# A change to a kernel

A Trainium2 kernel in Tile for eight cores. Each change is traced through the code before it is run; then its result is given, and at the end why.

## The inputs

From the reference program:

~~~python
kernel_name = 'mk_recurrent_d1_jaxref_r4_7fabcd'
_drawn_inputs = setup_float32
def setup_float32(seed: int=0):
    np.random.seed(seed)
    _w = jnp.asarray
    def _L0_attn_setup():
        import jax, jax.numpy as jnp
        import numpy as np
        B, S, D = (4, 512, 256)
        SCALE = 1.0 / np.sqrt(D)
        key = jax.random.key(0)
        k1, k2, k3 = jax.random.split(key, 3)
        x = jax.random.normal(k1, (B, S, D), dtype=jnp.float32)
        bound = 1.0 / np.sqrt(D)
        W_qk = jax.random.uniform(k2, (D, D), minval=-bound, maxval=bound, dtype=jnp.float32)
        W_v = jax.random.uniform(k3, (D, D), minval=-bound, maxval=bound, dtype=jnp.float32)
        alibi_slope = jnp.full((1,), 0.5, dtype=jnp.float32)
        return {'x': x, 'W_qk': W_qk, 'W_v': W_v, 'alibi_slope': alibi_slope}
    _L0_attn_in = _L0_attn_setup()
    def _L0_ffn_setup():
        import math
        import jax, jax.numpy as jnp
        import numpy as np
        B, S, D, F, E = (8, 512, 256, 1024, 8)
        CAPACITY_FACTOR = 1.0
        key = jax.random.key(0)
        k1, k2, k3, k4 = jax.random.split(key, 4)
        x = jax.random.normal(k1, (B, S, D), dtype=jnp.float32)
        Wr = jax.random.normal(k2, (D, E), dtype=jnp.float32) * (1.0 / math.sqrt(D))
        W1 = jax.random.normal(k3, (E, D, F), dtype=jnp.float32) * (1.0 / math.sqrt(D))
        W2 = jax.random.normal(k4, (E, F, D), dtype=jnp.float32) * (1.0 / math.sqrt(F))
        return {'x': x, 'Wr': Wr, 'W1': W1, 'W2': W2}
    _L0_ffn_in = _L0_ffn_setup()
    _d = {'L0_attn_x': _L0_attn_in['x'], 'L0_attn_W_qk': _L0_attn_in['W_qk'], 'L0_attn_W_v': _L0_attn_in['W_v'], 'L0_attn_alibi_slope': _L0_attn_in['alibi_slope'], 'L0_ffn_Wr': _L0_ffn_in['Wr'], 'L0_ffn_W1': _L0_ffn_in['W1'], 'L0_ffn_W2': _L0_ffn_in['W2']}
    _x0 = _d['L0_attn_x']
    _d['L0_attn_x'] = jax.random.normal(jax.random.fold_in(jax.random.key(0), 1), (2, 2048, 256), dtype=_x0.dtype)
    del _x0
    return _d
def setup_float32(seed=0):
    import zlib
    import numpy as np
    out = dict(_drawn_inputs(seed))
    spreads = {}
    factors = {'L0_attn_W_qk': 3.262}
    for name, (base, spread) in spreads.items():
        noise = np.random.default_rng([zlib.crc32(name.encode()), seed]).standard_normal(out[name].shape)
        drawn = base * np.exp(spread * noise) if base else spread * noise
        out[name] = jnp.asarray(drawn.astype(out[name].dtype))
    for name, factor in factors.items():
        out[name] = (out[name] * factor).astype(out[name].dtype)
    return out
def setup_inputs():
    return {k: jnp.asarray(v).astype(jnp.bfloat16) for k, v in setup_float32(0).items()}
~~~

## The kernel

This version passes the check below.

~~~python
import numpy as np
import concourse.bass as bass
from concourse import mybir
from concourse.libnrt import PhysicalAddress
from concourse.replica_groups import logical_to_physical_core_id, get_dma_mask_from_physical
BF = mybir.dt.bfloat16
F32 = mybir.dt.float32
I32 = mybir.dt.int32
ALU = mybir.AluOpType
ACT = mybir.ActivationFunctionType
AX = mybir.AxisListType
ENG = mybir.EngineType
D = 256
F = 1024
E = 8
CAP = 512
EPS = 1e-5
PHASES = (0, 1, 2, 3)
BANKS = {'b': 3, 't': 2, 'm': 2}
DIRECT = (2, 3)
def input_shard_spec():
    ax = ("core_a", "core_b", "hbm")
    return {"L0_ffn_W1": (ax, None, None), "L0_ffn_W2": (ax, None, None)}
def _percore():
    t = np.zeros((8, 37), np.float32)
    for c in range(8):
        t[c, 0] = c - 8
        t[c, 1] = -128 * (c % 4)
        t[c, 2] = c // 4
        t[c, 3:7] = [16 * (c // 4) + 4 * j + c % 4 for j in range(4)]
        t[c, 7] = 128 * (c % 4)
        t[c, 36] = -128.0 * (c % 4) * 2.0 ** 100
        t[c, 8:12] = [128 * ((c + s) % 4) for s in range(4)]
        for s in range(1, 4):
            t[c, 12 + 8 * (s - 1) + 4 * (c // 4) + (c + s) % 4] = 1.0
    return t
ORDER = """
13v 9t 15v 39g 17v 10s 19v k1 11t 16v 14v 20v 127v 41g 40s 43v 12v 42s 18v 44v k3 21t 122t 22s 25v 26v 23s 86v 123s 27v 24v 28v 77v 29g 75s 31g 76v
74v 126v 128v k5 78t 87v 92v 80t 88s 124g 45v 79s 93v 46v 81s 47v 96g 95v k1 48t 49t 50v 103s 94v 109g 84t 52v 51v 116s 53v 108g 99t 97t 102v 85s 54t
100v 117g 55t 110s 56v 98v 82t 115g 58v 101s 57v 113t 59v 62v 111t 60g 83s 70v 63v 66v 112s 71v k1 201t 67v 125v 114s 64g 89v 188t 202v 106t 104t 189v
107s 68g 129t 105s 222t 90v 130v 140v 190v 131t 141v 72g 191s 203t 223v 142t 220t 152v 261s 143v 153v 194t 204v 154t 146t 221v 164s 144t 147s 155v
218t 165v 176v 145s 195v 158t 219v 177s 156t 159s 132v 205v 224v 166t 91v 192v 148t 157v 225s 167v 193v 168t 149v 133v 170t 206s 150g 134v 169v 178t
160t 179v 135v 136v 137v 171s 226v 138v 207v 139v 208v 227v 180t 161s 172t 162g 181s 182t 173s 120t 174g 183s 118t 121v 241t 119v 184t 242v 239t 185s
237t 186g 240v 243t 238v 196t 209t 244v 211t 210s 197t 212v 198s 245v 228t 262g 246s 213t 229v 199t 214t 273g 200v 230t 215v 232t 231v 216t 284g 233v
253t 217s 247v 265v 249t 254v 264s 234t 250v 296g 266v 275s 251t 276v 267v 255t 252v 235t 256v 277v 286s 257t 248v 236s 278v 287v 298s 288t 259v 258t
289v 299v 290v 300v 260s 301t 302v 303v
"""
class _Plan:
    def __init__(self):
        self.ops, self.writer, self.readers = [], {}, {}
    def __call__(self, engs, fn, r="", w="", dur=0.0, pre=0.0, lat=0.0, ps=None, bias=0.0):
        if isinstance(engs, str):
            engs = {engs: dur}
        r, w = r.split(), w.split()
        i = len(self.ops)
        deps = sorted({p for k in r for p in self.writer[k]})
        self.ops.append(dict(i=i, engs=engs, fn=fn, deps=deps, pre=pre, lat=lat, ps=ps, bias=bias, r=r, w=w))
        for k in r:
            self.readers.setdefault(k, []).append(i)
        for k in w:
            self.writer.setdefault(k, []).append(i)
            if k in ("rxq", "stq"):
                self.writer[k] = [i]
        return i
def kernel(tc, ins, outs):
    nc = tc.nc
    x, out = ins["L0_attn_x"], outs[0]
    xf = x[:, :, :].rearrange("b s d -> (b s) d")
    of = out[:, :, :].rearrange("b s d -> (b s) d")
    pid = nc.sync.partition_id()
    pcore = nc.inline_tensor(_percore(), name="pcore_tab")
    with (
        tc.sbuf_pool(name="sb", bufs=1) as sb,
        tc.tile_pool(name="dr", bufs=1, space=bass.MemoryType.DRAM) as dr,
        tc.psum_pool(name="pb", bufs=BANKS["b"]) as pb,
        tc.psum_pool(name="pt", bufs=BANKS["t"]) as pt,
        tc.psum_pool(name="pm", bufs=BANKS["m"]) as pm,
        tc.psum_pool(name="pw", bufs=1) as pw,
    ):
        V, S, G, T = nc.vector, nc.scalar, nc.gpsimd, nc.tensor
        eng_of = {"v": V, "s": S, "g": G, "t": T}
        tiles = {}
        def new(name, shape, dtype=F32):
            tiles[name] = sb.tile(shape, dtype, name=name)
            return tiles[name]
        def bank(tag, name, shape, dtype=F32):
            tiles[name] = {"b": pb, "t": pt, "m": pm}[tag].tile(shape, dtype, name=name, tag=tag)
            return tiles[name]
        st_own, em_own = new("st_own", [128, 8]), new("em_own", [128, 4])
        st_all, em_all = new("st_all", [128, 8, 8]), new("em_all", [128, 8, 4])
        fin = [new(f"fin{j}", [128, 8, D], BF) for j in range(4)]
        gbuf = dr.tile([4, 8, 128, D], BF, name="gbuf")
        def iota(t, pattern, mul):
            G.iota(t[:], pattern=pattern, base=0, channel_multiplier=mul, allow_small_or_imprecise_dtypes=True)
        pmi = new("pmi", [128, 128])
        iota(pmi, [[1, 128]], -1)
        iota8 = new("iota8", [128, 8])
        G.iota(iota8[:], pattern=[[1, 8]], base=-8, channel_multiplier=0, allow_small_or_imprecise_dtypes=True)
        with tc.collective(
            replica_groups=[list(range(8))],
            shared_outs=[st_all[:], em_all[:], gbuf[:]] + [f[:] for f in fin],
            sems=10,
        ) as cc:
            sem_e, sem_s, sem_g, sem_f = cc.sems[0], cc.sems[1], cc.sems[2:6], cc.sems[6:10]
            with tc.manual_schedule(engines={ENG.PE, ENG.Activation, ENG.DVE, ENG.Pool}):
                xo = [new(f"xo{h}", [128, 2, D], BF) for h in range(2)]
                xown = [xo[j // 2][:, j % 2, :] for j in range(4)]
                xv = xf.rearrange("(b j k p) d -> b k p j d", b=2, j=4, k=4)
                bsel = pid // 4
                ksel = pid % 4
                wr = new("wr", [128, 2, E], BF)
                S.dma_start(out=wr[:], in_=ins["L0_ffn_Wr"][:, :].rearrange("(a p) e -> p a e", p=128))
                slb = new("slb", [128, 1], BF)
                S.dma_start(out=slb[:], in_=ins["L0_attn_alibi_slope"][:].unsqueeze(0).broadcast_to([128, 1]))
                for h in range(2):
                    nc.sync.dma_start(out=xo[h][:], in_=xv[bass.ds(bsel, 1), bass.ds(ksel, 1), :, 2 * h:2 * h + 2].rearrange("b k p j d -> (b k p) j d"))
                pc = new("pc", [128, 37])
                nc.sync.dma_start(out=pc[:], in_=pcore[bass.ds(pid, 1), :].broadcast_to([128, 37]))
                xk = [[new(f"xk{h}{s}", [128, 2, D], BF) for s in range(1, 4)] for h in range(2)]
                def load_keys(h, s):
                    return nc.sync.dma_start(out=xk[h][s - 1][:], in_=xv[bass.ds(bsel, 1), bass.ds((pid + s) % 4, 1), :, 2 * h:2 * h + 2].rearrange("b k p j d -> (b k p) j d"))
                wqk = new("wqk", [128, 2, D], BF)
                nc.sync.dma_start(out=wqk[:], in_=ins["L0_attn_W_qk"][:, :].rearrange("(a p) e -> p a e", p=128))
                for s in range(1, 4):
                    load_keys(0, s)
                wv = new("wv", [128, 2, D], BF)
                nc.sync.dma_start(out=wv[:], in_=ins["L0_attn_W_v"][:, :].rearrange("(a p) e -> p a e", p=128))
                load_keys(1, 1)
                w1 = [new(f"w1_{h}", [128, 2, 512], BF) for h in range(2)]
                w1s = ins["L0_ffn_W1"][0, :, :].rearrange("(a p) (h f) -> h p a f", p=128, h=2)
                w2 = new("w2", [128, 8, D], BF)
                warm = new("warm", [128, 512], BF)
                V.memset(warm[:], 0.0)
                wact = new("wact", [128, 2])
                V.memset(wact[:], 1.0)
                S.preload_act_table_set("natural_log_exp_and_others")
                wp = pw.tile([128, 512], F32, name="wp")
                def keep_clock(n):
                    for _ in range(n):
                        T.matmul(wp[:], lhsT=warm[:, 0:128], rhs=warm[:], start=True, stop=True)
                iota32 = new("iota32", [32, 1])
                iota(iota32, [[0, 1]], 1)
                offs = new("offs", [128, 4])
                iota(offs, [[-512, 4]], 0)
                sidx = new("sidx", [128, 4])
                iota(sidx, [[128, 4]], 1)
                iotas = new("iotas", [32, CAP])
                iota(iotas, [[1, CAP]], 0)
                negj = new("negj", [128, 128], BF)
                V.memset(negj[:], -1.0 / 256.0)
                epsb = new("epsb", [128, 1])
                V.memset(epsb[:], EPS)
                ones = new("ones", [128, 1], BF)
                V.memset(ones[:], 1.0)
                ones32 = new("ones32", [128, 128], BF)
                V.memset(ones32[:], 1.0)
                m33 = new("m33", [128, 33], BF)
                V.memset(m33[:, 0:1], 0.0)
                sc = new("sc", [128, 33], BF)
                V.memset(sc[:, 0:1], 0.0)
                gt = [new(f"gt{j}", [128, D], BF) for j in range(4)]
                for j in range(4):
                    V.memset(gt[j][:], 0.0)
                ident = new("ident", [128, 128], BF)
                V.tensor_scalar(out=ident[:], in0=pmi[:], scalar1=0.0, scalar2=None, op0=ALU.is_equal)
                cent = new("cent", [128, 128], BF)
                V.tensor_tensor(out=cent[:], in0=ident[:], in1=negj[:], op=ALU.add)
                tri = new("tri", [128, 128], BF)
                V.tensor_scalar(out=tri[:], in0=pmi[:], scalar1=0.0, scalar2=None, op0=ALU.is_ge)
                strict = new("strict", [128, 128], BF)
                V.tensor_scalar(out=strict[:], in0=pmi[:], scalar1=0.0, scalar2=None, op0=ALU.is_gt)
                tab = new("tab", [32, 130], BF)
                V.tensor_scalar(out=tab[:, 129:130], in0=iota32[:], scalar1=0.0, scalar2=None, op0=ALU.is_gt)
                def centered(dst_ps, w, blk):
                    for a in range(2):
                        T.matmul(dst_ps, lhsT=(cent if a == blk else negj)[:], rhs=w[:, a, :], start=(a == 0), stop=(a == 1))
                keep_clock(4)
                wrh = new("wrh", [128, 2, E], BF)
                wrl = new("wrl", [128, 2, E], BF)
                wrc = bank("m", "wrc", [128, 2, E])
                for a in range(2):
                    centered(wrc[:, a, :], wr, a)
                V.tensor_copy(wrh[:], wrc[:])
                V.tensor_tensor(out=wrl[:], in0=wrc[:], in1=wrh[:], op=ALU.subtract)
                keep_clock(3)
                slope = new("slope", [128, 1])
                V.tensor_copy(slope[:], slb[:])
                sloff = new("sloff", [128, 4])
                V.tensor_scalar(out=sloff[:], in0=offs[:], scalar1=slope[:], scalar2=None, op0=ALU.mult)
                op = _Plan()
                def released(key, at):
                    op("x" + key, None, w=key, dur=0.0, pre=0.0, lat=at)
                for k, at in (("xo0", 3.65), ("xo1", 4.05), ("pc", 4.25), ("wqk", 5.05), ("xk01", 5.4), ("xk02", 5.8), ("xk03", 6.2), ("wv", 6.6), ("xk11", 7.0)):
                    released(k, at)
                def affine(e, out_, in_, scale, bias_):
                    if e == "s":
                        S.activation(out=out_, in_=in_, func=ACT.Identity, scale=scale, bias=bias_)
                    else:
                        eng_of[e].tensor_scalar(out=out_, in0=in_, scalar1=scale, scalar2=bias_, op0=ALU.mult, op1=ALU.add)
                def copy(e, out_, in_):
                    if e == "s":
                        S.copy(out_, in_)
                    else:
                        eng_of[e].tensor_copy(out_, in_)
                def evac(src, dst, r, w, shape_view, engs):
                    op(engs, lambda e: copy(e, shape_view(dst), tiles[src][:]), r=r, w=w)
                def transposes(name, src, n, r):
                    def fn(e):
                        ps = bank("t", name, [128, n, 128], BF)
                        for t in range(n):
                            T.transpose(ps[:, t, :], src(t), ident[:])
                    op("t", fn, r=r, w=name, dur=(0.107 if name.startswith("xops") else 0.066) * n, ps=("t", name))
                EV = {"v": 0.33, "s": 0.48}
                xoT = [new(f"xoT{h}", [128, 2, 2, 128], BF) for h in range(2)]
                mvo = new("mvo", [128, 4, 2])
                def stats(t):
                    st = new(f"st{t}", [128, 6])
                    def a(e):
                        V.bn_stats(out=st[:], in_=xown[t])
                    def b(e):
                        V.bn_aggr(out=mvo[:, t, :], in_=st[:])
                    op("v", a, r=f"xo{t // 2}", w=f"st{t}", dur=0.34)
                    op("v", b, r=f"st{t}", w="mvo", dur=0.07)
                for h in range(2):
                    transposes(f"xops{h}", lambda i, h=h: xo[h][:, i % 2, (i // 2) * 128:(i // 2 + 1) * 128], 4, f"xo{h}")
                    op({"s": 0.48, "v": 0.33}, lambda e, h=h: copy(e, xoT[h][:].rearrange("p a t q -> p (a t) q"), tiles[f"xops{h}"][:]), r=f"xops{h}", w=f"xoT{h}")
                for t in range(4):
                    stats(t)
                def logits(e):
                    lg = bank("m", "lg", [128, 4, E])
                    for j in range(4):
                        for i in range(4):
                            T.matmul(lg[:, j, :], lhsT=xoT[j // 2][:, i // 2, j % 2, :], rhs=(wrh, wrl)[i % 2][:, i // 2, :], start=(i == 0), stop=(i == 3))
                op("t", logits, r="xoT0 xoT1", w="lg", dur=0.38, ps=("m", "lg"))
                rso, nbo = st_own[:, 0:4], st_own[:, 4:8]
                lnv = new("lnv", [128, 4])
                op("s", lambda e: S.activation(out=lnv[:], in_=mvo[:, :, 1], func=ACT.Ln, bias=epsb[:]), r="mvo", w="lnv", dur=0.19)
                op("s", lambda e: S.activation(out=rso, in_=lnv[:], func=ACT.Exp, scale=-0.5), r="lnv", w="rso", dur=0.1)
                op("v", lambda e: V.scalar_tensor_tensor(out=nbo, in0=mvo[:, :, 0], scalar=-1.0, in1=rso, op0=ALU.mult, op1=ALU.mult), r="rso mvo", w="nbo", dur=0.07)
                lmx = new("lmx", [128, 4])
                cand = new("cand", [128, 4, E])
                op("v", lambda e: V.tensor_reduce(out=lmx[:], in_=tiles["lg"][:], axis=AX.X, op=ALU.max), r="lg", w="lmx", dur=0.1)
                ceq = new("ceq", [128, 4, E])
                op("v", lambda e: V.tensor_tensor(out=ceq[:], in0=tiles["lg"][:], in1=lmx[:].unsqueeze(2).broadcast_to([128, 4, E]), op=ALU.is_equal), r="lg lmx", w="ceq", dur=0.1)
                def score_expert(e):
                    state["gate"] = V.tensor_tensor(out=cand[:], in0=ceq[:], in1=iota8[:].unsqueeze(1).broadcast_to([128, 4, E]), op=ALU.mult)
                op("v", score_expert, r="ceq", w="cand", dur=0.1)
                state = {}
                def argmax(e):
                    state["em"] = V.tensor_reduce(out=em_own[:], in_=cand[:], axis=AX.X, op=ALU.min)
                op("v", argmax, r="cand", w="em", dur=0.1)
                def share(e, all_, own, sem):
                    inc = cc.remote_dma_broadcast_einops(all_[:], own[:], remote_sem=sem, repeat="R p f -> S p R f")
                    cc.wait_inc(sem, inc, acquire=[all_[:]])
                def share_experts(e):
                    share(e, em_all, em_own, sem_e)
                    def after(dma):
                        tc.add_manual_dep(dma.ins, state["gate"].ins.name, mybir.DependencyInfo(mybir.DependencyClass.Sync, mybir.DependencyReason.DATA), reason="load behind the exchange")
                    for s in (2, 3):
                        after(load_keys(1, s))
                    for h in range(2):
                        after(nc.sync.dma_start(out=w1[h][:], in_=w1s[h]))
                    after(nc.sync.dma_start(out=w2[:], in_=ins["L0_ffn_W2"][0, :, :].rearrange("(a p) d -> p a d", p=128)))
                op("g", lambda e: share(e, st_all, st_own, sem_s), r="nbo rso", w="sents", dur=0.05)
                op("d", None, r="sents", w="exs", pre=0.25, dur=0.14, lat=0.25)
                op("g", share_experts, r="em sents", w="sent", dur=0.05)
                op("d", None, r="sent", w="ex", pre=0.25, dur=0.14, lat=0.25)
                op("ug", None, r="cand", w="ldok", dur=0.86)
                prev = "ldok ex"
                for k, t in (("xk12", 0.4), ("xk13", 0.4), ("w1_0", 0.8), ("w1_1", 0.8), ("w2", 1.6)):
                    op("d", None, r=prev, w=k, pre=-0.17 if k == "xk12" else -0.85, dur=t, lat=0.75)
                    prev = k
                rel = new("rel", [128, 512])
                op({"v": 0.6, "g": 0.99}, lambda e: eng_of[e].tensor_tensor(out=rel[:].rearrange("p (s q) -> p s q", s=4), in0=pmi[:].unsqueeze(1).broadcast_to([128, 4, 128]), in1=pc[:, 8:12].unsqueeze(2).broadcast_to([128, 4, 128]), op=ALU.add), r="pc", w="rel")
                bias = [new(f"bias{o}", [128, 512]) for o in range(4)]
                for o in range(1, 4):
                    op({"s": 0.71, "v": 0.46, "g": 0.75}, lambda e, o=o: affine(e, bias[o][:], rel[:], slope[:], sloff[:, o:o + 1]), r="rel", w=f"bias{o}")
                pen = new("pen", [128, 512])
                BIG = 2.0 ** 100
                def penalty(e):
                    if e == "s":
                        S.activation(out=pen[:], in_=rel[:], func=ACT.Relu, scale=BIG, bias=pc[:, 36:37])
                    else:
                        V.tensor_scalar(out=pen[:], in0=rel[:], scalar1=pc[:, 7:8], scalar2=BIG, op0=ALU.is_gt, op1=ALU.mult)
                op({"v": 0.4, "s": 0.71}, penalty, r="rel pc", w="pen")
                op("v", lambda e: V.scalar_tensor_tensor(out=bias[0][:], in0=rel[:], scalar=slope[:], in1=pen[:], op0=ALU.mult, op1=ALU.subtract), r="pen rel", w="bias0", dur=0.66)
                em_v = em_all[:].rearrange("p (b k) j -> p b j k", b=2)
                dm = new("dm", [128, 32], BF)
                op("v", lambda e: V.tensor_scalar(out=m33[:, 1:33].rearrange("p (b j k) -> p b j k", b=2, j=4), in0=em_v, scalar1=pc[:, 0:1], scalar2=None, op0=ALU.is_equal), r="ex pc", w="m", dur=0.15)
                op("v", lambda e: V.tensor_tensor_scan(out=sc[:, 1:33], data0=ones32[:, 0:32], data1=m33[:, 1:33], initial=0.0, op0=ALU.mult, op1=ALU.add), r="m", w="sc", dur=0.12)
                op("v", lambda e: V.tensor_tensor(out=dm[:], in0=m33[:, 1:33], in1=m33[:, 0:32], op=ALU.subtract), r="m", w="dm", dur=0.09)
                def first_slot(e):
                    T.matmul(bank("b", "bps", [32, 1])[:], lhsT=sc[:, 0:32], rhs=ones[:], start=True, stop=True)
                def column_table(e):
                    ct = bank("b", "ct", [32, 129])
                    T.matmul(ct[:, 128:129], lhsT=m33[:, 0:32], rhs=ones[:], start=True, stop=True)
                    T.matmul(ct[:, 0:128], lhsT=dm[:], rhs=tri[:], start=True, stop=True)
                op("t", first_slot, r="sc", w="bps", dur=0.04, ps=("b", "bps"))
                op("t", column_table, r="m dm", w="ct", dur=0.12, ps=("b", "ct"))
                bnd = new("bnd", [32, 1])
                op("v", lambda e: V.tensor_copy(bnd[:], tiles["bps"][:]), r="bps", w="bnd", dur=0.07)
                op({"s": 0.16, "v": 0.14}, lambda e: copy(e, tab[:, 0:129], tiles["ct"][:]), r="ct", w="tab")
                ge = [new(f"ge{h}", [32, w_], BF) for h, w_ in ((0, 128), (1, 384))]
                for h, sl, d in ((0, slice(0, 128), 0.2), (1, slice(128, 512), 0.33)):
                    op("v", lambda e, h=h, sl=sl: V.tensor_scalar(out=ge[h][:], in0=iotas[:, sl], scalar1=bnd[:, 0:1], scalar2=None, op0=ALU.is_ge), r="bnd", w=f"ge{h}", dur=d)
                dv = {}
                def slots_0(e):
                    dps = bank("b", "dps0", [128, 1, 130])
                    T.matmul(dps[:, 0, :], lhsT=ge[0][:], rhs=tab[:], start=True, stop=True)
                def slots_1(e):
                    dps = bank("b", "dps1", [128, 3, 130])
                    for t in range(3):
                        T.matmul(dps[:, t, :], lhsT=ge[1][:, t * 128:(t + 1) * 128], rhs=tab[:], start=True, stop=True)
                op("t", slots_0, r="ge0 tab", w="dps0", dur=0.12, ps=("b", "dps0"))
                op("t", slots_1, r="ge1 tab", w="dps1", dur=0.3, ps=("b", "dps1"))
                idx = [new(f"idx{t}", [128, 1], I32) for t in range(4)]
                xe = [new(f"xe{t}", [128, D], BF) for t in range(4)]
                th = [new(f"th{h}", [128, 1 + 2 * h]) for h in range(2)]
                for h in range(2):
                    op("v", lambda e, h=h: V.tensor_tensor(out=th[h][:], in0=sidx[:, h:1 + 3 * h], in1=tiles[f"dps{h}"][:, :, 128], op=ALU.subtract), r=f"dps{h}", w=f"th{h}", dur=0.07)
                for t in range(4):
                    h, i = min(t, 1), max(t - 1, 0)
                    cnt, junk = new(f"cnt{t}", [128, 1]), new(f"junk{t}", [128, 127], BF)
                    op("v", lambda e, h=h, i=i, cnt=cnt, junk=junk: V.tensor_scalar(out=junk[:], in0=tiles[f"dps{h}"][:, i, 0:127], scalar1=th[h][:, i:i + 1], scalar2=0.0, op0=ALU.is_le, op1=ALU.add, accum_out=cnt[:]), r=f"th{h} dps{h}", w=f"cnt{t}", dur=0.26)
                    op("v", lambda e, h=h, i=i, t=t, cnt=cnt: V.scalar_tensor_tensor(out=idx[t][:], in0=tiles[f"dps{h}"][:, i, 129:130], scalar=128.0, in1=cnt[:], op0=ALU.mult, op1=ALU.add), r=f"cnt{t} dps{h}", w=f"idx{t}", dur=0.07)
                    op("g", lambda e, t=t: G.indirect_dma_start(out=xe[t][:], out_offset=None, in_=xf, in_offset=bass.IndirectOffsetOnAxis(ap=idx[t][:], axis=0)), r=f"idx{t}" + (f" xeq{t - 1}" if t else ""), w=f"xeq{t}", dur=0.96)
                    op("d", None, r=f"xeq{t}", w=f"xe{t}", pre=0.5, dur=0.19, lat=0.75)
                NO = {"v": 0.26, "s": 0.49, "g": 0.53}
                xno = new("xno", [128, 4, D], BF)
                for t in range(4):
                    op(NO, lambda e, t=t: affine(e, xno[:, t, :], xown[t], st_own[:, t:t + 1], st_own[:, 4 + t:5 + t]), r=f"rso nbo xo{t // 2}", w="xno")
                xnoT = [new(f"xnoT{a}", [128, 4, 128], BF) for a in range(2)]
                qT = [new(f"qT{a}", [128, 512], BF) for a in range(2)]
                for a in range(2):
                    transposes(f"xnops{a}", lambda t, a=a: xno[:, t, a * 128:(a + 1) * 128], 4, "xno")
                    op(EV, lambda e, a=a: copy(e, xnoT[a][:], tiles[f"xnops{a}"][:]), r=f"xnops{a}", w=f"xnoT{a}")
                def query(a):
                    def fn(e):
                        ps = bank("b", f"qps{a}", [128, 512])
                        for kk in range(2):
                            T.matmul(ps[:], lhsT=wqk[:, kk, a * 128:(a + 1) * 128], rhs=xnoT[kk][:].rearrange("p t q -> p (t q)"), start=(kk == 0), stop=(kk == 1))
                    return fn
                for a in range(2):
                    op("t", query(a), r="xnoT0 xnoT1 wqk", w=f"qps{a}", dur=0.5, ps=("b", f"qps{a}"))
                    op({"s": 0.48, "v": 0.6}, lambda e, a=a: S.mul(qT[a][:], tiles[f"qps{a}"][:], 1.0 / 16.0) if e == "s" else V.tensor_scalar(out=qT[a][:], in0=tiles[f"qps{a}"][:], scalar1=1.0 / 16.0, scalar2=None, op0=ALU.mult), r=f"qps{a}", w=f"qT{a}")
                lsh = [new(f"lsh{i}", [128, 4, E]) for i in range(3)]
                hp = new("hp", [128, 4])
                hsum, hinv = new("hsum", [128, 4]), new("hinv", [128, 4])
                op("v", lambda e: V.tensor_tensor(out=lsh[0][:], in0=tiles["lg"][:], in1=lmx[:].unsqueeze(2).broadcast_to([128, 4, E]), op=ALU.subtract), r="lg lmx", w="lsh0", dur=0.1)
                op("v", lambda e: V.tensor_tensor(out=lsh[1][:], in0=lsh[0][:], in1=rso.unsqueeze(2).broadcast_to([128, 4, E]), op=ALU.mult), r="lsh0 rso", w="lsh1", dur=0.1)
                op("s", lambda e: S.activation(out=lsh[2][:], in_=lsh[1][:], func=ACT.Exp), r="lsh1", w="lsh2", dur=0.12)
                op("v", lambda e: V.tensor_reduce(out=hsum[:], in_=lsh[2][:], axis=AX.X, op=ALU.add), r="lsh2", w="hsum", dur=0.1)
                op("v", lambda e: V.reciprocal(out=hinv[:], in_=hsum[:]), r="hsum", w="hinv", dur=0.09)
                op("v", lambda e: V.scalar_tensor_tensor(out=hp[:], in0=hinv[:], scalar=0.5, in1=rso, op0=ALU.mult, op1=ALU.mult), r="hinv rso", w="hp", dur=0.07)
                stm, sst = new("stm", [128, 3, 8, 8]), new("sst", [128, 3, 8])
                op("v", lambda e: V.tensor_tensor(out=stm[:], in0=st_all[:].rearrange("p r v -> p v r").unsqueeze(1).broadcast_to([128, 3, 8, 8]), in1=pc[:, 12:36].rearrange("p (s r) -> p s r", s=3).unsqueeze(2).broadcast_to([128, 3, 8, 8]), op=ALU.mult), r="exs pc", w="stm", dur=0.27)
                op("v", lambda e: V.tensor_reduce(out=sst[:], in_=stm[:], axis=AX.X, op=ALU.add), r="stm", w="sst", dur=0.27)
                xn = [new(f"xn{c}", [128, 3, D], BF) for c in range(4)]
                xnT = [[new(f"xnT{c}{a}", [128, 3, 128], BF) for a in range(2)] for c in range(4)]
                for c in range(4):
                    for k in range(3):
                        op(NO, lambda e, c=c, k=k: affine(e, xn[c][:, k, :], xk[c // 2][k][:, c % 2, :], sst[:, k, c:c + 1], sst[:, k, 4 + c:5 + c]), r=f"sst xk{c // 2}{k + 1}", w=f"xn{c}")
                    for a in range(2):
                        nm = f"xnps{c}{a}"
                        transposes(nm, lambda k, a=a, c=c: xn[c][:, k, a * 128:(a + 1) * 128], 3, f"xn{c}")
                        op({"v": 0.27, "s": 0.37}, lambda e, a=a, c=c, nm=nm: copy(e, xnT[c][a][:], tiles[nm][:]), r=nm, w=f"xnT{c}")
                wvT = new("wvT", [128, 2, D], BF)
                transposes("wvps", lambda i: wv[:, i % 2, (i // 2) * 128:(i // 2 + 1) * 128], 4, "wv")
                op(EV, lambda e: copy(e, wvT[:].rearrange("p a (b q) -> p (a b) q", b=2), tiles["wvps"][:]), r="wvps", w="wvT")
                emf, oh, oho = new("emf", [128, 32]), new("oh", [128, E, 32], BF), new("oho", [128, 4, E], BF)
                op({"v": 0.09, "g": 0.25}, lambda e: eng_of[e].tensor_copy(emf[:].rearrange("p (b j k) -> p b j k", b=2, j=4), em_v), r="ex", w="emf")
                op({"v": 0.34}, lambda e: V.tensor_tensor(out=oh[:], in0=emf[:].unsqueeze(1).broadcast_to([128, E, 32]), in1=iota8[:].unsqueeze(2).broadcast_to([128, E, 32]), op=ALU.is_equal), r="emf", w="oh")
                op({"v": 0.1}, lambda e: V.tensor_tensor(out=oho[:], in0=em_own[:].unsqueeze(2).broadcast_to([128, 4, E]), in1=iota8[:].unsqueeze(1).broadcast_to([128, 4, E]), op=ALU.is_equal), r="em", w="oho")
                before, e128 = new("before", [32, 4]), new("e128", [128, 4])
                op({"v": 0.13}, lambda e: V.tensor_scalar(out=before[:], in0=pc[0:32, 3:7], scalar1=iota32[:], scalar2=None, op0=ALU.is_gt), r="pc", w="before")
                op({"v": 0.07}, lambda e: V.tensor_scalar(out=e128[:], in0=em_own[:], scalar1=128.0, scalar2=1024.0, op0=ALU.mult, op1=ALU.add), r="em", w="e128")
                def column_counts(e):
                    cps = bank("m", "cps", [32, E])
                    for q in range(E):
                        T.matmul(cps[:, q:q + 1], lhsT=oh[:, q, :], rhs=ones[:], start=True, stop=True)
                op("t", column_counts, r="oh", w="cps", dur=0.36, ps=("m", "cps"))
                ccol = new("ccol", [32, 4, E], BF)
                op({"v": 0.1}, lambda e: V.tensor_tensor(out=ccol[:], in0=tiles["cps"][:].unsqueeze(1).broadcast_to([32, 4, E]), in1=before[:].unsqueeze(2).broadcast_to([32, 4, E]), op=ALU.mult), r="cps before", w="ccol")
                def ranks(e):
                    rk = bank("m", "rk", [128, 4, E])
                    flat = rk[:].rearrange("p j e -> p (j e)")
                    T.matmul(flat, lhsT=strict[:], rhs=oho[:].rearrange("p j e -> p (j e)"), start=True, stop=False)
                    T.matmul(flat, lhsT=ones32[0:32, :], rhs=ccol[:].rearrange("p j e -> p (j e)"), start=False, stop=True)
                op("t", ranks, r="oho ccol", w="rk", dur=0.24, ps=("m", "rk"))
                rnb = new("rnb", [128, 4])
                rsel, rown, big, rnk, cidx = new("rsel", [128, 4, E]), new("rown", [128, 4]), new("big", [128, 4]), new("rnk", [128, 4]), new("cidx", [128, 4], I32)
                op("v", lambda e: V.tensor_tensor(out=rsel[:], in0=tiles["rk"][:], in1=oho[:], op=ALU.mult), r="rk oho", w="rsel", dur=0.1)
                op("v", lambda e: V.tensor_reduce(out=rown[:], in_=rsel[:], axis=AX.X, op=ALU.add), r="rsel", w="rown", dur=0.1)
                rint, rdiv = new("rint", [128, 4], I32), new("rdiv", [128, 4], I32)
                op("v", lambda e: V.tensor_copy(rint[:], rown[:]), r="rown", w="rint", dur=0.07)
                op("v", lambda e: V.tensor_scalar(out=rdiv[:], in0=rint[:], scalar1=384, scalar2=None, op0=ALU.bitwise_and), r="rint", w="rdiv", dur=0.07)
                op("v", lambda e: V.tensor_scalar(out=big[:], in0=rown[:], scalar1=float(CAP), scalar2=65536.0, op0=ALU.is_ge, op1=ALU.mult), r="rown", w="big", dur=0.07)
                op("v", lambda e: V.tensor_tensor(out=rnk[:], in0=rown[:], in1=e128[:], op=ALU.add), r="rown e128", w="rnk", dur=0.07)
                op("v", lambda e: V.tensor_tensor(out=rnb[:], in0=rnk[:], in1=big[:], op=ALU.add), r="rnk big", w="rnb", dur=0.07)
                op("v", lambda e: V.scalar_tensor_tensor(out=cidx[:], in0=rdiv[:], scalar=7.0, in1=rnb[:], op0=ALU.mult, op1=ALU.add), r="rdiv rnb", w="cidx", dur=0.07)
                gs = [new(f"gs{t}", [128, D], BF) for t in range(4)]
                xeT = [new(f"xeT{t}", [128, 2, 128], BF) for t in range(4)]
                hT = [[new(f"hT{t}{h}", [128, 4, 128], BF) for h in range(2)] for t in range(4)]
                def up(t, h):
                    def fn(e):
                        ps = bank("b", f"hps{t}{h}", [128, 4, 128])
                        for fb in range(4):
                            for a in range(2):
                                T.matmul(ps[:, fb, :], lhsT=w1[h][:, a, fb * 128:(fb + 1) * 128], rhs=xeT[t][:, a, :], start=(a == 0), stop=(a == 1))
                    return fn
                def relu(t, h):
                    def fn(e):
                        if e == "s":
                            S.activation(out=hT[t][h][:], in_=tiles[f"hps{t}{h}"][:], func=ACT.Relu)
                        else:
                            V.tensor_scalar(out=hT[t][h][:], in0=tiles[f"hps{t}{h}"][:], scalar1=0.0, scalar2=None, op0=ALU.max)
                    return fn
                def down(t):
                    def fn(e):
                        ps = bank("m", f"yps{t}", [128, D])
                        for fb in range(8):
                            T.matmul(ps[:], lhsT=hT[t][fb // 4][:, fb % 4, :], rhs=w2[:, fb, :], start=(fb == 0), stop=(fb == 7))
                    return fn
                def send(t):
                    def fn(e):
                        inc = cc.remote_dma_broadcast_einops(gbuf[t], gs[t][:], remote_sem=sem_g[t], repeat="R p f -> S R p f")
                        state[f"sent{t}"] = inc
                    return fn
                for t in range(4):
                    nmu, xec = new(f"nmu{t}", [128, 1]), new(f"xec{t}", [128, D], BF)
                    def mean(e, t=t, nmu=nmu, xec=xec):
                        if e == "s":
                            S.activation(out=xec[:], in_=xe[t][:], func=ACT.Copy, scale=-1.0 / 256.0, accum_out=nmu[:])
                        else:
                            eng_of[e].tensor_scalar(out=xec[:], in0=xe[t][:], scalar1=-1.0 / 256.0, scalar2=0.0, op0=ALU.mult, op1=ALU.add, accum_out=nmu[:])
                    def center(e, t=t, nmu=nmu, xec=xec):
                        if e == "s":
                            S.activation(out=xec[:], in_=xe[t][:], func=ACT.Identity, bias=nmu[:])
                        else:
                            eng_of[e].tensor_scalar(out=xec[:], in0=xe[t][:], scalar1=nmu[:], scalar2=None, op0=ALU.add)
                    op({"s": 0.4, "v": 0.2}, mean, r=f"xe{t}", w=f"nmu{t}")
                    op({"s": 0.4, "v": 0.2, "g": 0.9}, center, r=f"nmu{t} xe{t}", w=f"xec{t}")
                    transposes(f"xeps{t}", lambda a, xec=xec: xec[:, a * 128:(a + 1) * 128], 2, f"xec{t}")
                    op({"v": 0.2, "s": 0.35}, lambda e, t=t: copy(e, xeT[t][:], tiles[f"xeps{t}"][:]), r=f"xeps{t}", w=f"xeT{t}")
                    for h in range(2):
                        op("t", up(t, h), r=f"xeT{t} w1_{h}", w=f"hps{t}{h}", dur=0.53, ps=("b", f"hps{t}{h}"))
                        op({"s": 0.48, "v": 0.6}, relu(t, h), r=f"hps{t}{h}", w=f"hT{t}{h}")
                    op("t", down(t), r=f"hT{t}0 hT{t}1 w2", w=f"yps{t}", dur=1.05, ps=("m", f"yps{t}"))
                    op({"s": 0.26, "v": 0.34}, lambda e, t=t: copy(e, gs[t][:], tiles[f"yps{t}"][:]), r=f"yps{t}", w=f"gs{t}")
                    op("g", send(t), r=f"gs{t}", w=f"gsq{t}", dur=0.1)
                    op("d", None, r=f"gsq{t}", w=f"gr{t}", pre=0.25, dur=1.46, lat=0.2)
                def attend_out(j):
                    def project(e):
                        oT = state[f"oT{j}"]
                        ps = bank("m", f"spo{j}", [128, D])
                        for a in range(2):
                            T.matmul(ps[:], lhsT=oT[:, a, :], rhs=wvT[:, a, :], start=(a == 0), stop=(a == 1))
                    op("t", project, r=f"oT{j} wvT" + (f" gg{j}" if j in DIRECT else ""), w=f"spo{j}", dur=0.27, ps=("m", f"spo{j}"))
                sn = [new(f"sn{j}", [128, D], BF) for j in range(4)]
                for j in range(4):
                    nch = j + 1
                    sbf = new(f"sbf{j}", [128, nch, 512])
                    mx, nmx, l, rl, rlh = (new(f"{nm}{j}", [128, w_]) for nm, w_ in (("mx", nch), ("nmx", 1), ("l", 1), ("rl", 1), ("rlh", 1)))
                    p = new(f"p{j}", [128, 4 * nch, 128], BF)
                    pT = new(f"pT{j}", [128, 4 * nch, 128], BF)
                    oT = new(f"oT{j}", [128, 2, 128], BF)
                    def score(c, j=j):
                        def fn(e):
                            ps = bank("b", f"sps{j}{c}", [128, 512])
                            for part in range(2):
                                for a in range(2):
                                    rhs = xnT[c][a][:].rearrange("p t q -> p (t q)") if part else xnoT[a][:, c, :]
                                    T.matmul(ps[:, 128:512] if part else ps[:, 0:128], lhsT=qT[a][:, j * 128:(j + 1) * 128], rhs=rhs, start=(a == 0), stop=(a == 1))
                        return fn
                    for c in range(nch):
                        op("t", score(c), r=f"qT0 qT1 xnoT0 xnoT1 xnT{c}", w=f"sps{j}{c}", dur=0.52, ps=("b", f"sps{j}{c}"))
                        op("v", lambda e, c=c, j=j, sbf=sbf, mx=mx: V.tensor_tensor_reduce(out=sbf[:, c, :], in0=tiles[f"sps{j}{c}"][:], in1=bias[j - c][:], scale=1.0, scalar=-3.0e38, op0=ALU.add, op1=ALU.max, accum_out=mx[:, c:c + 1]), r=f"sps{j}{c} bias{j - c}", w=f"sbf{j}", dur=0.61)
                    op("v", lambda e, mx=mx, nmx=nmx: V.tensor_reduce(out=nmx[:], in_=mx[:], axis=AX.X, op=ALU.max, negate=True), r=f"sbf{j}", w=f"nmx{j}", dur=0.07)
                    op("s", lambda e, p=p, sbf=sbf, nmx=nmx, l=l: S.activation(out=p[:].rearrange("p a b -> p (a b)"), in_=sbf[:].rearrange("p a b -> p (a b)"), func=ACT.Exp, bias=nmx[:], accum_out=l[:]), r=f"sbf{j} nmx{j}", w=f"p{j}", dur=0.29 + 0.425 * nch)
                    op("v", lambda e, rl=rl, l=l: V.reciprocal(out=rl[:], in_=l[:]), r=f"p{j}", w=f"rl{j}", dur=0.07)
                    op("v", lambda e, rl=rl, rlh=rlh, j=j: V.tensor_tensor(out=rlh[:], in0=rl[:], in1=hp[:, j:j + 1], op=ALU.mult), r=f"rl{j} hp", w=f"rlh{j}", dur=0.07)
                    for c in range(nch):
                        nm = f"pps{j}{c}"
                        transposes(nm, lambda b, p=p, c=c: p[:, 4 * c + b, :], 4, f"p{j}")
                        op(EV, lambda e, pT=pT, c=c, nm=nm: copy(e, pT[:, 4 * c:4 * c + 4, :], tiles[nm][:]), r=nm, w=f"pT{j}")
                    def values(a, j=j, nch=nch, pT=pT):
                        def fn(e):
                            last = j == PHASES[-1]
                            if a and last:
                                ps = bank("b", f"opsb{j}", [128, 1, 128])
                            else:
                                ps = tiles[f"ops{j}"] if a else bank("m", f"ops{j}", [128, 2, 128])
                            for kb in range(4 * nch):
                                key = xn[kb // 4][:, kb % 4 - 1, :] if kb % 4 else xno[:, kb // 4, :]
                                T.matmul(ps[:, 0 if last else a, :], lhsT=key[:, a * 128:(a + 1) * 128], rhs=pT[:, kb, :], start=(kb == 0), stop=(kb == 4 * nch - 1))
                        return fn
                    vr = f"pT{j} xno " + " ".join(f"xn{c}" for c in range(nch))
                    op("t", values(0), r=vr, w=f"opsa{j} ops{j}", dur=0.264 * nch, ps=("m", f"ops{j}"))
                    if j == PHASES[-1]:
                        op("t", values(1), r=vr + f" opsa{j}", w=f"opsb{j}", dur=0.264 * nch, ps=("b", f"opsb{j}"))
                    else:
                        op("t", values(1), r=vr + f" opsa{j}", w=f"ops{j}", dur=0.264 * nch)
                    if j == PHASES[-1]:
                        for a in range(2):
                            op({"s": 0.16, "v": 0.2}, lambda e, oT=oT, j=j, a=a: copy(e, oT[:, a, :], tiles[f"opsb{j}"][:, 0, :] if a else tiles[f"ops{j}"][:, 0, :]), r=f"opsb{j}" if a else f"ops{j}", w=f"oT{j}")
                    else:
                        op({"s": 0.26, "v": 0.34}, lambda e, oT=oT, j=j: copy(e, oT[:], tiles[f"ops{j}"][:]), r=f"ops{j}", w=f"oT{j}")
                    state[f"oT{j}"] = oT
                    state[f"rlh{j}"] = rlh
                    if j not in DIRECT:
                        attend_out(j)
                        op({"s": 0.36, "v": 0.39}, lambda e, j=j, rlh=rlh: S.activation(out=sn[j][:], in_=tiles[f"spo{j}"][:], func=ACT.Copy, scale=rlh[:]) if e == "s" else V.tensor_scalar(out=sn[j][:], in0=tiles[f"spo{j}"][:], scalar1=rlh[:], scalar2=None, op0=ALU.mult), r=f"spo{j} rlh{j}", w=f"sn{j}")
                op("s", lambda e: S.activation(out=wact[:, 1:2], in_=wact[:, 1:2], func=ACT.Tanh), r="xe1 lnv", w="tanhtab", dur=1.37)
                op.writer["stq"] = []
                gflat = gbuf[:].rearrange("t r p d -> (t r p) d")
                def gather(j):
                    def fn(e):
                        if j == PHASES[0]:
                            for t in range(4):
                                cc.wait_inc(sem_g[t], state[f"sent{t}"], acquire=[gbuf[t]])
                        G.indirect_dma_start(out=gt[j][:], out_offset=None, in_=gflat, in_offset=bass.IndirectOffsetOnAxis(ap=cidx[:, j:j + 1], axis=0), oob_is_err=False)
                    return fn
                for i, j in enumerate(PHASES):
                    op("g", gather(j), r="gr0 gr1 gr2 gr3 cidx" + (f" gtq{PHASES[i - 1]}" if i else ""), w=f"gtq{j}", dur=0.96)
                    op("d", None, r=f"gtq{j}", w=f"gt{j}", pre=0.5, dur=0.19, lat=0.75)
                    thn, pr, pr2 = (new(f"{nm}{j}", [128, D], BF) for nm in ("thn", "pr", "prs"))
                    op("s", lambda e, j=j, thn=thn: S.activation(out=thn[:], in_=gt[j][:], func=ACT.Tanh, scale=hp[:, j:j + 1]), r=f"gt{j} hp tanhtab", w=f"thn{j}", dur=0.4)
                    if j in DIRECT:
                        op("v", lambda e, j=j, thn=thn, pr=pr: V.scalar_tensor_tensor(out=pr[:], in0=thn[:], scalar=1.0, in1=gt[j][:], op0=ALU.add, op1=ALU.mult), r=f"thn{j} gt{j}", w=f"gg{j}", dur=0.34)
                        if j == PHASES[-1]:
                            gl = new(f"gl{j}", [128, D], BF)
                            op({"v": 0.26, "s": 0.4, "g": 0.55}, lambda e, j=j, pr=pr, gl=gl: S.mul(gl[:], pr[:], state[f"rlh{j}"][:]) if e == "s" else eng_of[e].tensor_scalar(out=gl[:], in0=pr[:], scalar1=state[f"rlh{j}"][:], scalar2=None, op0=ALU.mult), r=f"rlh{j} gg{j}", w=f"gl{j}")
                            attend_out(j)
                            op("v", lambda e, j=j, gl=gl, pr2=pr2: V.tensor_tensor(out=pr2[:], in0=tiles[f"spo{j}"][:], in1=gl[:], op=ALU.mult), r=f"spo{j} gl{j}", w=f"prs{j}", dur=0.34)
                        else:
                            attend_out(j)
                            op("v", lambda e, j=j, pr=pr, pr2=pr2: V.scalar_tensor_tensor(out=pr2[:], in0=tiles[f"spo{j}"][:], scalar=state[f"rlh{j}"][:], in1=pr[:], op0=ALU.mult, op1=ALU.mult), r=f"spo{j} rlh{j} gg{j}", w=f"prs{j}", dur=0.4)
                    else:
                        op("v", lambda e, j=j, pr=pr: V.tensor_tensor(out=pr[:], in0=sn[j][:], in1=gt[j][:], op=ALU.mult), r=f"sn{j} gt{j}", w=f"pr{j}", dur=0.2)
                        op("v", lambda e, thn=thn, pr=pr, pr2=pr2: V.scalar_tensor_tensor(out=pr2[:], in0=thn[:], scalar=1.0, in1=pr[:], op0=ALU.add, op1=ALU.mult), r=f"thn{j} pr{j}", w=f"prs{j}", dur=0.34)
                    op("v", lambda e, j=j, pr2=pr2: V.tensor_tensor(out=fin[j][:, 0, :], in0=pr2[:], in1=xown[j], op=ALU.add), r=f"prs{j}", w=f"fin{j}", dur=0.2)
                    op(f"u{j}", None, r=f"fin{j}", w=f"snd{j}", dur=3.0)
                    for q in range(2):
                        op("store", None, r=f"snd{j} stq", w=f"stq st{j}{q}", dur=0.73, pre=-0.1)
                        op(f"e{j}{q}", None, r=f"st{j}{q}", w=f"end{j}{q}", dur=1.3)
                for tok in ORDER.split():
                    if tok[0] == "k":
                        keep_clock(int(tok[1:]))
                        continue
                    o = op.ops[int(tok[:-1])]
                    o["fn"](tok[-1])
            ov = of.rearrange("(b j k p) d -> j b p k d", b=2, j=4, k=4)
            for arm in tc.SwitchCoreId([ENG.Pool, ENG.SP]):
                node = int(arm) // 128
                r = arm.logical % 8
                dst = logical_to_physical_core_id(arm.logical - r, node)
                if r == 0:
                    cc.wait_entry_barrier(synchronizes=[em_all[:]])
                    n = 0
                    for q in range(1, 8):
                        n += bin(get_dma_mask_from_physical(logical_to_physical_core_id(arm.logical + q, node), dst)).count("1")
                    for j in PHASES:
                        cc.wait_inc(sem_f[j], n, acquire=[fin[j][:, 1:8]])
                        for b in range(2):
                            nc.sync.dma_start(out=ov[j, b], in_=fin[j][:, 4 * b:4 * b + 4, :])
                else:
                    pa = PhysicalAddress.from_phys(dst, node_id=node)
                    mask = get_dma_mask_from_physical(arm.pa.phys, dst)
                    for j in PHASES:
                        cc.remote_dma(fin[j][:, r, :], fin[j][:, 0, :], remote_sem=sem_f[j], pid=pa.pnc, routing_id=pa.rid, dma_engine_mask=mask)
~~~

## The check

Each version is built for the chip and then run in the instruction-level simulator with its race detector on. The run must end, and the outputs must be finite and agree with the reference within bounds. A version can fail by a data race, a semaphore race, a deadlock, NaN or inf, wrong values, a read of memory that it has not written, or a refusal by the build. The simulator fills memory that was never written with NaN and refuses most reads of bytes that still belong to an earlier tile. Tile gives a tile its slot at its first write; tiles of one tag take their slots in the order in which the code first writes them, while other ready work may be reordered; a deadlock over slots is found when the kernel is built.

## Change 1, to the kernel above

~~~diff
--- before.py
+++ after.py
@@ -35,14 +35,14 @@
             t[c, 12 + 8 * (s - 1) + 4 * (c // 4) + (c + s) % 4] = 1.0
     return t
 ORDER = """
-13v 9t 15v 39g 17v 10s 19v k1 11t 16v 14v 20v 127v 41g 40s 43v 12v 42s 18v 44v k3 21t 122t 22s 25v 26v 23s 86v 123s 27v 24v 28v 77v 29g 75s 31g 76v
-74v 126v 128v k5 78t 87v 92v 80t 88s 124g 45v 79s 93v 46v 81s 47v 96g 95v k1 48t 49t 50v 103s 94v 109g 84t 52v 51v 116s 53v 108g 99t 97t 102v 85s 54t
-100v 117g 55t 110s 56v 98v 82t 115g 58v 101s 57v 113t 59v 62v 111t 60g 83s 70v 63v 66v 112s 71v k1 201t 67v 125v 114s 64g 89v 188t 202v 106t 104t 189v
-107s 68g 129t 105s 222t 90v 130v 140v 190v 131t 141v 72g 191s 203t 223v 142t 220t 152v 261s 143v 153v 194t 204v 154t 146t 221v 164s 144t 147s 155v
-218t 165v 176v 145s 195v 158t 219v 177s 156t 159s 132v 205v 224v 166t 91v 192v 148t 157v 225s 167v 193v 168t 149v 133v 170t 206s 150g 134v 169v 178t
-160t 179v 135v 136v 137v 171s 226v 138v 207v 139v 208v 227v 180t 161s 172t 162g 181s 182t 173s 120t 174g 183s 118t 121v 241t 119v 184t 242v 239t 185s
-237t 186g 240v 243t 238v 196t 209t 244v 211t 210s 197t 212v 198s 245v 228t 262g 246s 213t 229v 199t 214t 273g 200v 230t 215v 232t 231v 216t 284g 233v
-253t 217s 247v 265v 249t 254v 264s 234t 250v 296g 266v 275s 251t 276v 267v 255t 252v 235t 256v 277v 286s 257t 248v 236s 278v 287v 298s 288t 259v 258t
+13v 9t 15v 39g 11t 19v 10s 17v 12v 18v 40g 16v 41s 14v k2 21t 43v 20v 25v 42g 44v 22s 23s k2 122t 26v 24v 27v 123s 77v 29g 75g 28v 76v 74v 31g 127v k4
+78t 92v 80t 126v 93v 79s 124g 45v 81v 96g 94s 46v 47v k2 82t 95v 102g 103s 101v 48t 49t 108v 109g 97t 83s 50v 106t 51v 52v 115g 98s 53v 54t 84t 107s
+117v 110g 56v 116v 55t 58v 85s 99t 57v 104t 59v 62v 100s 60g 66v 105s 63v k1 120t 67v 70v 218t 121v 64g 125v 118t 111t 71v 219v 119s 188t 112s 113t
+128v 68g 189v 220t 114s 203t 140v 221v 72g 141s 201t 204v 152s 142t 129t 261s 143v 241t 153g 202v 146t 164v 242v 144t 165g 147s 154t 176v 222t 145s
+155v 177v 156t 130v 223v 178t 158t 157s 179v 224v 86v 166t 205v 225s 182t 159v 180t 167v 183v 168t 181v 206s 148t 226v 190v 169v 170t 191s 149v 207v
+160t 87v 150g 171s 192v 88s 184t 161s 162g 89v 172t 90v 185s 91v 193v 227v 186g 208v 131t 243t 132v 239t 173s 133v 244v 174g 194t 240v 237t 195s 209t
+136v 238v 196t 210s 197t 137v 211t 245v 134v 198s 138v 228t 135v 246s 139v 212v 199t 229v 262g 230t 213t 231v 200v 232t 273g 214t 233v 253t 247v 215s
+248v 255t 284g 254v 216t 256v 249t 264s 265v 251t 250v 296g 234t 252s 266v 217v 275s 235t 267v 276v 277v 257t 286s 278v 287v 236s 298s 288t 259v 258t
 289v 299v 290v 300v 260s 301t 302v 303v
 """
 class _Plan:
~~~

### Trace

1. Contents of the diff.
   - The single hunk replaces the `ORDER` string, all but its last line. No op body, tile, shape, semaphore or index expression changes.
   - It alters the emission order on PE, Activation, DVE and Pool, the engine letters of some ops, and the `k` counts that feed `wp`.
   - The PSUM tags touched are `b` (3 slots), `t` (2) and `m` (2). The exchanges touched are ops 29, 31, 150, 162, 174 and 186.

2. Op numbers, counted from the `op(...)` calls.
   - 0-8 `released`; 9-12 `xops`/`xoT`; 13-20 stats; 21 `lg`; 22-24 lnv, rso, nbo; 25-28 lmx, ceq, cand, em; 29 and 31 shares.
   - 39 rel; 40-42 bias1-3; 43 pen; 44 bias0; 45-59 routing; 60, 64, 68, 72 gathers; 74-77 xno; 78-85 xnoT and q; 86-91 hp chain; 92-93 sst.
   - 94-121 xn/xnT, seven per c; 122-123 wvT; 124-139 emf to cidx; 140, 152, 164, 176 start the four expert tiles.
   - 188, 201, 218, 237 start the attention phases; 261 tanh; 262, 273, 284, 296 final gathers.
   - The tail fits: 288 is `project` for j=2 and 303 is `fin3`.

3. Is any op lost or doubled? The missing numbers in each range are those with `fn` None: 30, 32-38, 61, 65, 69, 73, 151, 163, 175, 187, 263, 268-272, 274, 279-283, 285, 291-295, 297. Every other number from 9 to 303 appears once; for example 101-107 are spread as `102g 103s 101v`, `106t`, `107s`, `104t`, `105s`. Nothing lacks its writer by omission.

4. First reads, front part.
   - `21t` follows `10s` and `12v`. `22s` follows 14, 16, 18 and 20. `24v` follows `23s`, and `29g` follows `24v`.
   - `31g` reads `state["gate"]`, which `27v` set, and `em_own`, which `28v` wrote.
   - `75g` sits between the shares and reads `st_own`, complete after 24. `78t` follows 77, 75, 76 and 74.
   - `92v` follows `29g`; `124g` and `45v` follow `31g`. `109g` reads `xk[1][1]`, whose load is issued inside 31.
   - `97t` follows 96, 94 and 95; `106t` follows 102, 103 and 101; `120t` follows 115, 117 and 116; `111t` follows 108, 109 and 110. All are written first.

5. First reads, middle and tail.
   - `218t` needs xnT0 (98, 100) and qT (83, 85), all earlier. `220t` needs 105 and 107; `241t` needs 112 and 114; `243t` needs 119 and 121.
   - `224v` follows 219, 221 and 223; `205v` follows 204 and 202; `245v` follows 242, 244, 240 and 238.
   - `148t` follows 147 and 145; `184t` follows 183 and 181; `172t` follows 169 and 171.
   - `193v` and `208v` follow `91v`. `139v` follows 135 and 138, and `262g` follows `139v`.
   - `257t` follows 254, 256, 250 and 252. `234t` follows 229, 231 and 233.

6. Tag `b`, three slots: does a new tile ever precede the last reader of the tile three before it?
   - Order: qps0, bps, ct, dps0, qps1, dps1, sps20, sps00, sps21, sps11, sps10, sps32, hps01, hps00, sps22, hps10, hps11, hps31, hps30, hps20, hps21, sps33, sps31, sps30, opsb3.
   - First trips: dps0 (`54t`) follows `83s`; qps1 (`84t`) follows `50v`; dps1 (`55t`) follows `51v`.
   - sps20 needs dps0's readers 56, 58 and 59, all before `218t`. sps21 needs dps1's readers 57, 62, 63, 66, 67, 70 and 71; `71v` precedes `220t`.
   - Middle: sps32 follows 221, hps01 follows 204, hps00 follows 202, sps22 follows 242, hps10 follows 147, hps11 follows 145, hps31 follows 223, hps30 follows 157, hps20 follows 159, hps21 follows 183.
   - Last: sps33 follows 181, sps31 follows 169, sps30 follows 171, opsb3 follows 244. Each waited reader is earlier in one total order, so no cycle forms.

7. Tag `t`, two slots. Order: xops0, xops1, wvps, xnops0, xnops1, xnps00, xnps11, xnps01, xnps10, xnps31, xnps30, xnps20, xnps21, xeps0, xeps1, xeps3, xeps2, pps00, pps10, pps11, pps20, pps21, pps22, pps32, pps33, pps30, pps31.
   - The freeing readers come in time: 10 before 122, 12 before 78, 123 before 80, 79 before 97, 81 before 106, 98 before 99, 107 before 104, 100 before 120, 105 before 118, 121 before 111, 119 before 113, 112 before 142, 114 before 154.
   - Then 143 before 178, 155 before 166, 179 before 194, 167 before 209, 195 before 211, 210 before 228, 212 before 230, 229 before 232, 231 before 253, 233 before 255, 254 before 249, 256 before 251.

8. Tag `m`, two slots, is the tightest because `lg` lives long. Order: wrc, lg, cps, yps0, yps1, yps3, yps2, rk, ops0, spo0, ops1, spo1, ops2, ops3, spo2, spo3.
   - `129t` takes wrc's slot. yps0 then needs cps or lg finished: cps's reader is `130v`, lg's readers are 25, 26 and 86, and both `130v` and `86v` precede `148t`, so yps1 at `160t` finds the other slot free.
   - yps3 follows 149, yps2 follows 161, rk follows 185, ops0 follows 173, spo0 follows 132, ops1 follows 198, spo1 follows 200, ops2 follows 215, ops3 follows 217, spo2 follows 236, spo3 follows `259v`. No slot deadlock.

9. Do reordered matmuls break accumulation? In `values`, column group 0 of a bank ends with its `stop` before group 1 starts, and `start` clears bits, not data. `232t` between 213 and 214 is a transpose into another tile's bank. `ranks` stays whole inside one op. The sums survive.

10. Are the new engine choices legal? The Trainium skill states that GpSimd cannot access PSUM, so each `g` token is checked.
    - `39g`, `40g`, `42g`, `75g`, `96g`, `102g`, `109g`, `110g`, `115g`, `124g`, `153g` and `165g` use SBUF operands only. `center` for `g` takes `xe` and `nmu`.
    - `41s`, `94s`, `141s` and `152s` enter the Activation branches written for them. `mean` on `s` writes `nmu` through `accum_out`, as the `v` form does.
    - `81v`, `51v` and `149v` read one PSUM input each.

11. The sends now run 0, 1, 3, 2. Could a wait be met by the wrong one? `remote_sem=sem_g[t]` gives each its own semaphore, and `262g` waits on all four through `state[f"sent{t}"]`, set by then. 186 and 174 precede 262 on Pool, so Pool does not wait for a send behind it.

12. Could Pool block across cores? `124g` needs `em_all`, but 29 and 31 are queued ahead of it on every core. `153g` needs xe1 from `64g`, and `165g` needs xe2 from `68g`, both earlier. The final gathers stay 262, 273, 284, 296.

13. Weighing. The change is a reschedule whose every producer precedes its consumer and whose slots always free earlier in the order. The riskiest new placement is the late `86v`, which closes the `m` bank of `lg`; it stands ahead of `160t`, which takes that bank. Rounding may shift slightly from the engine swaps, using paths the ops already define. The forecast is a pass.

Verdict before the run: it passes the check (chance of passing: 93 in 100).

### Result

The version passed the check.

## Why change 1 passed

A near version read memory that it had not written, or went out of bounds:

~~~text
concourse.bass_interp.WorkerFailure: Worker process crashed during simulation: 2 (exit code 1), 3 (exit code 1), 4 (exit code 1), 5 (exit code 1), 6 (exit code 1), 7 (exit code 1), 8 (exit code 1)
Worker 2 raised RuntimeError: Attempt to read data for sbuf tensor fin0_117 (id: 8) accessed memory that's uninitialized
(The other workers' errors are in this exception's `raised`, and on stderr.)
~~~

From that version to this one:

~~~diff
--- before.py
+++ after.py
@@ -17,5 +17,5 @@
 EPS = 1e-5
 PHASES = (0, 1, 2, 3)
-BANKS = {"b": 3, "t": 2, "m": 2}
+BANKS = {'b': 3, 't': 2, 'm': 2}
 DIRECT = (2, 3)
 def input_shard_spec():
@@ -36,4 +36,13 @@
     return t
 ORDER = """
+13v 9t 15v 39g 11t 19v 10s 17v 12v 18v 40g 16v 41s 14v k2 21t 43v 20v 25v 42g 44v 22s 23s k2 122t 26v 24v 27v 123s 77v 29g 75g 28v 76v 74v 31g 127v k4
+78t 92v 80t 126v 93v 79s 124g 45v 81v 96g 94s 46v 47v k2 82t 95v 102g 103s 101v 48t 49t 108v 109g 97t 83s 50v 106t 51v 52v 115g 98s 53v 54t 84t 107s
+117v 110g 56v 116v 55t 58v 85s 99t 57v 104t 59v 62v 100s 60g 66v 105s 63v k1 120t 67v 70v 218t 121v 64g 125v 118t 111t 71v 219v 119s 188t 112s 113t
+128v 68g 189v 220t 114s 203t 140v 221v 72g 141s 201t 204v 152s 142t 129t 261s 143v 241t 153g 202v 146t 164v 242v 144t 165g 147s 154t 176v 222t 145s
+155v 177v 156t 130v 223v 178t 158t 157s 179v 224v 86v 166t 205v 225s 182t 159v 180t 167v 183v 168t 181v 206s 148t 226v 190v 169v 170t 191s 149v 207v
+160t 87v 150g 171s 192v 88s 184t 161s 162g 89v 172t 90v 185s 91v 193v 227v 186g 208v 131t 243t 132v 239t 173s 133v 244v 174g 194t 240v 237t 195s 209t
+136v 238v 196t 210s 197t 137v 211t 245v 134v 198s 138v 228t 135v 246s 139v 212v 199t 229v 262g 230t 213t 231v 200v 232t 273g 214t 233v 253t 247v 215s
+248v 255t 284g 254v 216t 256v 249t 264s 265v 251t 250v 296g 234t 252s 266v 217v 275s 235t 267v 276v 277v 257t 286s 278v 287v 236s 298s 288t 259v 258t
+289v 299v 290v 300v 260s 301t 302v 303v
 """
 class _Plan:
@@ -54,6 +63,4 @@
                 self.writer[k] = [i]
         return i
-    def order(self, free, bufs):
-        return []
 def kernel(tc, ins, outs):
     nc = tc.nc
@@ -537,5 +544,4 @@
                         op("store", None, r=f"snd{j} stq", w=f"stq st{j}{q}", dur=0.73, pre=-0.1)
                         op(f"e{j}{q}", None, r=f"st{j}{q}", w=f"end{j}{q}", dur=1.3)
-                op.order({"t": 4.0, "v": 3.7, "s": 3.2, "g": 3.1, "d": 6.0}, BANKS)
                 for tok in ORDER.split():
                     if tok[0] == "k":
~~~

The rule comes from the code: a plan op emits its instructions only when `for tok in ORDER.split():` reaches its number and calls `o["fn"](tok[-1])`. The easiest break in a rewritten `ORDER` is therefore a number left out or placed before its producer. Here every op with a body, 9 to 303, appears once, and the writers of `fin[j][:, 0, :]` (`267v`, `278v`, `290v`, `303v`) are all present. Each PSUM slot's last reader also stands ahead of the tile that reuses it. The longest-held slot is that of `lg`, whose last reader `86v` stands ahead of `160t`, which takes it.

The near version shows the result of omission. Its `ORDER` held no token, so the loop emitted no op. `fin[j][:, 0, :]` was never written, yet the arms for `r` other than 0 still ran `cc.remote_dma(fin[j][:, r, :], fin[j][:, 0, :], ...)`. That source read is the likely access behind "sbuf tensor fin0_117 ... uninitialized" on worker 2. Workers 2 to 8 crashed, which fits the seven arms that send; the printed text gives the message of worker 2 only. `def order` returned `[]` and its result was discarded, so it filled nothing in.

A simulator pass does not settle the chip.

The trace in hindsight. The forecast was right. Step 3 decided it: it counts every op with a body, 9 to 303, as present exactly once, which is what the near version lacked. Steps 4 and 5 then place producers first, and steps 6 to 8 place the freeing readers of the three PSUM tags first; recounted, their sequences match the new `ORDER`. Step 6 leaves three freeing readers unnamed, `85s` before `188t`, `219v` before `203t` and `189v` before `201t`; all three hold. The result settles the doubt in step 13 about rounding from the engine swaps: the outputs stayed within the bounds in this run. No step rested on a left-out line.

To carry over. When a kernel emits its instructions from a hand-written order string, check that every op with a body appears exactly once and after its producers. Check also that each slot's last reader precedes the tile reusing it, and that the writers of buffers read outside the loop are present.
